# A change to a kernel

A Trainium2 kernel in raw Bass for eight cores. Each change is traced through the code before it is run; then its result is given, and at the end why.

## The inputs

From the reference program:

~~~python
kernel_name = 'mk_prb_d1_jaxref_1024_ee5abd'
def setup_inputs(seed: int = 0):
    np.random.seed(seed)
    _w = jnp.asarray
    def _L0_attn_setup():
        import jax, jax.numpy as jnp
        import numpy as np
        E = 1024
        H = 16
        D = E // H
        K = 17
        SCALE = D ** (-0.5)
        MAX_DIST = float(K // 2)
        MASK_PENALTY = 10000.0
        def _ln(x, g, b, eps=1e-05):
            mu = jnp.mean(x, axis=-1, keepdims=True)
            var = jnp.mean(jnp.square(x - mu), axis=-1, keepdims=True)
            return (x - mu) * jax.lax.rsqrt(var + eps) * g + b
        key = jax.random.key(seed)
        ks = jax.random.split(key, 6)
        def s(k, shape, std):
            return jax.random.normal(k, shape, jnp.float32) * std
        return {'x': jax.random.normal(ks[0], (4, 2048, E), jnp.float32), 'Wq': s(ks[1], (E, E), E ** (-0.5)), 'Wkv': s(ks[2], (E, 2 * E), E ** (-0.5)), 'q_g': jnp.ones((D,), jnp.float32), 'q_b': jnp.zeros((D,), jnp.float32), 'k_g': jnp.ones((D,), jnp.float32), 'k_b': jnp.zeros((D,), jnp.float32), 'Wwin': s(ks[3], (E, 2 * H), 0.1 * E ** (-0.5)), 'bwin': jnp.zeros((2 * H,), jnp.float32), 'Wout': s(ks[4], (E, E), E ** (-0.5))}
    _L0_attn_in = _L0_attn_setup()
    def _L0_ffn_setup():
        import jax, jax.numpy as jnp
        import numpy as np
        MANT_BITS = 8
        _PWL_X = jnp.linspace(-4.0, 4.0, 33, dtype=jnp.float32)
        _PWL_Y = 0.5 * _PWL_X * (1.0 + jax.lax.erf(_PWL_X / jnp.sqrt(jnp.float32(2.0))))
        def float2fix(x, mantissa_bits):
            s = jnp.float32(2.0 ** mantissa_bits)
            q = jnp.round(x * s) / s
            return x + jax.lax.stop_gradient(q - x)
        def pwlin_gelu_basic(x, mantissa_bits_in, mantissa_bits_out):
            xq = float2fix(x, mantissa_bits_in)
            y = jnp.interp(xq, _PWL_X, _PWL_Y)
            y = jnp.where(xq > 4.0, xq, jnp.where(xq < -4.0, jnp.float32(0.0), y))
            return float2fix(y, mantissa_bits_out)
        key = jax.random.key(seed)
        k_x, k_w1, k_b1, k_w2, k_b2 = jax.random.split(key, 5)
        dim, ff_dim = (1024, 4096)
        B, S = (32, 512)
        sc1 = 1.0 / np.sqrt(dim)
        sc2 = 1.0 / np.sqrt(ff_dim)
        return {'x': jax.random.normal(k_x, (B, S, dim), dtype=jnp.float32), 'w1': jax.random.uniform(k_w1, (dim, ff_dim), jnp.float32, -sc1, sc1), 'b1': jax.random.uniform(k_b1, (ff_dim,), jnp.float32, -sc1, sc1), 'w2': jax.random.uniform(k_w2, (ff_dim, dim), jnp.float32, -sc2, sc2), 'b2': jax.random.uniform(k_b2, (dim,), jnp.float32, -sc2, sc2)}
    _L0_ffn_in = _L0_ffn_setup()
    _d = {
        "L0_attn_x": _L0_attn_in["x"],
        "L0_attn_Wq": _L0_attn_in["Wq"],
        "L0_attn_Wkv": _L0_attn_in["Wkv"],
        "L0_attn_q_g": _L0_attn_in["q_g"],
        "L0_attn_q_b": _L0_attn_in["q_b"],
        "L0_attn_k_g": _L0_attn_in["k_g"],
        "L0_attn_k_b": _L0_attn_in["k_b"],
        "L0_attn_Wwin": _L0_attn_in["Wwin"],
        "L0_attn_bwin": _L0_attn_in["bwin"],
        "L0_attn_Wout": _L0_attn_in["Wout"],
        "L0_ffn_w1": _L0_ffn_in["w1"],
        "L0_ffn_b1": _L0_ffn_in["b1"],
        "L0_ffn_w2": _L0_ffn_in["w2"],
        "L0_ffn_b2": _L0_ffn_in["b2"],
    }
    _x0 = _d["L0_attn_x"]
    _d["L0_attn_x"] = jax.random.normal(jax.random.fold_in(jax.random.key(seed), 1), (4, 4096, 1024), dtype=_x0.dtype)
    del _x0
    return _d
~~~

## The kernel

This version passes the check below. Parts that the changes do not touch are left out, as marked.

~~~python
import numpy as np
import ml_dtypes
from contextlib import ExitStack
import concourse.bass as bass
import concourse.mybir as mybir
from concourse.bass_utils import run_bass_kernel_spmd
F32 = mybir.dt.float32
BF16 = mybir.dt.bfloat16
I32 = mybir.dt.int32
I16 = mybir.dt.int16
AF = mybir.ActivationFunctionType
ALU = mybir.AluOpType
AX = mybir.AxisListType
B, L, E = 4, 4096, 1024
H, D = 16, 64
F = 4096
T = 2048
NT = 16
EC = 8
FC = 32
SEC = 512
WK = 48
# ... lines 23 to 27 left out
        self.sem, self.n = sem, 0
    def step(self, ins):
        ins.then_inc(self.sem, 1)
        self.n += 1
    def join(self, eng):
        eng.wait_ge(self.sem, self.n)
def build_nc():
# ... lines 35 to 54 left out
    v_s = nc.dram_tensor("v_s", [T + 16, E], BF16, kind="Internal").ap()
# ... lines 56 to 60 left out
    with ctx:
        def psalloc(name, shape, dt):
            return ctx.enter_context(nc.psum_tensor(name, shape, dt))
        def sem(name):
            return ctx.enter_context(nc.semaphore(name))
        def at(name, off, shape, dt):
            return nc.alloc_sbuf_tensor_at(name, shape, dt, offset=SB0 + off)
        XN, OT, QT, W1A, W1B, WORK, CONST = 0, 32768, 65536, 98304, 131072, 164096, 210176
        xnT = at("xnT", XN, [128, EC * T], BF16)
# ... lines 70 to 72 left out
        wq = at("wq", OT, [128, EC * E], BF16)
        wk = at("wk", OT + 16384, [128, EC * E], BF16)
        wv = at("wv", W1A, [128, EC * E], BF16)
        width = at("width", CONST, [128, NT * H], F32)
        nshp = at("nshp", CONST + 1024, [128, NT * H], F32)
        cI = at("cI", CONST + 2048, [128, 128], BF16)
        cR = at("cR", CONST + 2304, [128, WK], BF16)
# ... lines 80 to 82 left out
        PA = psalloc("PA", [128, 2048], F32)
        PT = psalloc("PT", [128, 2048], BF16)
        PB = psalloc("PB", [128, 1024], F32)
# ... lines 86 to 89 left out
        s_w = [sem("s_wq"), sem("s_wk"), sem("s_wv")]
# ... lines 91 to 94 left out
        g_raw = sem("g_raw")
        a_raw = sem("a_raw")
# ... lines 97 to 102 stand in the diff
        p_mm = sem("p_mm")
# ... lines 104 to 113 stand in the diff
        w_th = sem("w_th")
        c_vld = [sem("c_vld%d" % i) for i in range(3)]
        c_pad = sem("c_pad")
        c_arg = sem("c_arg")
        c_tanh = sem("c_tanh")
        c_sc = sem("c_sc")
        c_lg = sem("c_lg")
# ... lines 121 to 126 left out
        c_o = sem("c_o")
# ... lines 128 to 153 left out
        vraw, graw, araw = Raw(v_raw), Raw(g_raw), Raw(a_raw)
        NCONST = 8
        LO = W1A + 16384
        xr = [at("xr%d" % i, LO + 4096 * i, [128, E], F32) for i in range(3)]
        xn = [at("xn%d" % i, LO + 12288 + 2048 * i, [128, E], BF16) for i in range(2)]
# ... lines 159 to 165 stand in the diff
        bmean = [at("bmean%d" % i, SM + 512 + 128 * i, [128, 32], F32) for i in range(2)]
        bm2 = [at("bm2%d" % i, SM + 768 + 128 * i, [128, 32], F32) for i in range(2)]
        bvar = [at("bvar%d" % i, SM + 1024 + 128 * i, [128, 32], F32) for i in range(2)]
        bsd = [at("bsd%d" % i, SM + 1280 + 128 * i, [128, 32], F32) for i in range(2)]
        brs = [at("brs%d" % i, SM + 1536 + 128 * i, [128, 32], F32) for i in range(2)]
# ... lines 171 to 177 stand in the diff
        mskt = at("mskt", SM + 3200, [128, 16], F32)
        cep = at("cep", SM + 3264, [128, 1], F32)
        qgs = at("qgs", SM + 3296, [128, 1], F32)
        qbs = at("qbs", SM + 3328, [128, 1], F32)
# ... lines 182 to 222 stand in the diff
        def tslot(e):
            return PT[:, (e % 2) * 1024:(e % 2 + 1) * 1024]
        def heads(t, np_):
            return t[0:np_, :].rearrange("p (h d) -> p h d", d=D)
        with nc.Block(no_gpsimd_drain=True) as blk:
            @blk.sync
            def _(sync):
                def x_load(t):
                    if t >= 3:
                        sync.wait_ge(x_n, t - 2)
                    if t < NT:
# ... lines 234 to 255 stand in the diff
                             in_=Wq.rearrange("(kc p) j -> p kc j", p=128)).then_inc(s_w[0], 16)
                gp.dma_start(out=wk[:].rearrange("p (kc j) -> p kc j", j=E),
                             in_=Wkv.rearrange("(kc p) j -> p kc j", p=128)[:, :, 0:E]).then_inc(s_w[1], 16)
                gp.dma_start(out=wv[:].rearrange("p (kc j) -> p kc j", j=E),
                             in_=Wkv.rearrange("(kc p) j -> p kc j", p=128)[:, :, E:2 * E]).then_inc(s_w[2], 16)
                gp.dma_start(out=wwinb[:].rearrange("p (kc j) -> p kc j", j=2 * H),
                             in_=Wwin.rearrange("(kc p) j -> p kc j", p=128)).then_inc(s_wwin, 16)
                gp.memset(cg0[:], -48.0)
                gp.memset(cg1[:], -47.75)
# ... lines 265 to 273 stand in the diff
                    if b >= 1:
                        gp.dma_start(out=w2b[(b - 1) * 256:b * 256, :], in_=w2[(b - 1) * 256:b * 256, :]
                                     ).then_inc(s_w2b, 16)
            @blk.vector
            def _(v):
                def x_stats(t):
# ... lines 280 to 315 stand in the diff
                    v.scalar_tensor_tensor(bvar[b % 2][0:np_, 0:w], bssq[b % 2][0:np_, 0:w], 1.0 / D, m2,
                                           ALU.mult, ALU.subtract).then_inc(p_var, 1)
                def scale(b):
                    np_, w = (128, 32) if b < 16 else (16, 16)
                    v.wait_ge(p_sd, b + 1)
                    vraw.step(v.reciprocal(brs[b % 2][0:np_, 0:w], bsd[b % 2][0:np_, 0:w]))
                    vraw.join(v)
                    for k, u in enumerate(pair_units(b)):
# ... lines 324 to 367 stand in the diff
                v.tensor_tensor(kT[:].rearrange("p (kc t) -> p kc t", t=T + 16)[:, :, T + 8:T + 16],
                                htmp[:].rearrange("p (kc r) -> p kc r", r=16)[:, :, 8:16],
                                mskt[:, 8:16].unsqueeze(1).broadcast_to([128, EC, 8]), ALU.mult)
            @blk.scalar
            def _(a):
                def x_dev(t):
# ... lines 374 to 382 stand in the diff
                    if t < NT:
                        a.activation(xnT[:].rearrange("p (kc t) -> p kc t", t=T)[:, :, t * 128:(t + 1) * 128],
                                     tslot(e).rearrange("p (kc t) -> p kc t", t=128), AF.Copy).then_inc(t_cp, 1)
# ... lines 386 to 392 stand in the diff
                        a.activation(htmp[:], tslot(e)[:, 0:128], AF.Identity, bias=kbs[:], scale=kgs[:]
                                     ).then_inc(t_cp, 1)
                    elif p == 0:
                        a.activation(qT[:, t * E:(t + 1) * E], tslot(e), AF.Identity, bias=qbs[:], scale=qgs[:]
                                     ).then_inc(t_cp, 1)
                    else:
                        a.activation(kT[:].rearrange("p (kc t) -> p kc t", t=T + 16)[:, :, 8 + t * 128:136 + t * 128],
                                     tslot(e).rearrange("p (kc t) -> p kc t", t=128), AF.Identity, bias=kbs[:],
                                     scale=kgs[:]).then_inc(t_cp, 1)
                a.dma_start(out=cI[:], in_=ident).then_inc(s_id, 16)
                for dst, src in ((cR, Rmc), (qgs, qg2), (qbs, qb2), (kgs, kg2), (kbs, kb2),
                                 (b1s, b1c), (mskt, mskin), (bwb, bwin1)):
                    a.dma_start(out=dst[:], in_=src).then_inc(s_const, 16)
# ... lines 406 to 455 stand in the diff
                    if e >= 2:
                        pe.wait_ge(t_cp, e - 1)
                    for kc in range(EC):
                        if np_ == 128:
                            ins = pe.transpose(tslot(e)[:, kc * 128:(kc + 1) * 128], src[:, kc * 128:(kc + 1) * 128], cI[:])
                        else:
                            ins = pe.transpose(tslot(e)[:, kc * 16:(kc + 1) * 16],
                                               src[0:16, kc * 128:(kc + 1) * 128], cI[0:16, 0:16])
                    ins.then_inc(t_tr, 1)
                def x_transposes(t):
                    pe.wait_ge(x_n, t + 1)
                    transposes(ev_x[t], xn[t % 2], rows_of(t))
# ... lines 468 to 485 stand in the diff
                                ins = pe.matmul(slot(i)[0:m, s * 512:(s + 1) * 512], lhs,
# ... lines 487 to 550 stand in the diff
                                     in_=Wout.rearrange("(kc p) j -> p kc j", p=128)[:, :, 0:512]
# ... lines 552 to 557 stand in the diff
                    if n < NT:
                        v.wait_ge(c_sc, n + 1)
# ... lines 560 to 567 stand in the diff
                        vraw.step(v.reduce_sum(sme[m % 2][:], hj(lg[m % 3]), AX.X))
                    if n < NT:
                        v.wait_ge(c_lg, n + 1)
# ... lines 571 to 574 left out
                    if n < NT:
                        vraw.join(v)
                        v.tensor_tensor(hj(lg[n % 3]), hj(lg[n % 3]), over_j(nmx[n % 2][:]), ALU.add).then_inc(c_sh, 1)
                    if m >= 0:
# ... lines 579 to 581 left out
                        v.tensor_tensor(
                            pn[m % 2][:].rearrange("p (c a j) -> p a c j", a=2, j=64)[:, :, :, 0:WK],
# ... lines 584 to 595 stand in the diff
                        a.activation(lg[n % 3][:], lg[n % 3][:], AF.Exp).then_inc(c_exp, 1)
                    n = it - 2
                    if 0 <= n < NT:
# ... lines 599 to 601 left out
                        a.activation(pt[n % 2][:], ptr(n), AF.Copy).then_inc(c_pt, 1)
                    n = it - 3
# ... lines 604 to 628 stand in the diff
                        if n >= 2:
                            pe.wait_ge(c_pt, n - 1)
                        for c in range(8):
                            ins = pe.transpose(ptr(n)[:, c * 128:(c + 1) * 128], pn[n % 2][:, c * 128:(c + 1) * 128],
                                               cI[:])
                        ins.then_inc(c_ptr, 1)
                    n = it - 3
                    if 0 <= n < NT:
# ... lines 637 to 640 left out
                        for ci in range(8):
                            for sub in range(4):
                                for par in range(2):
# ... lines 644 to 646 left out
                                    ins = pe.matmul(PB[p0:p0 + 64, q0:q0 + 32], vw[n % 3][p0:p0 + WK, v0:v0 + 64],
# ... lines 648 to 678 left out
        def ps1(g):
            return PB[:, (g % 2) * 512:(g % 2 + 1) * 512]
# ... lines 681 to 684 left out
        with nc.Block() as blk:
            @blk.sync
            def _(sync):
                def x_load(u):
                    if u >= 2:
                        sync.wait_ge(f_rst[u % 2], 16 * (u // 2))
                    sync.dma_start(out=xe[u % 2][:], in_=xm[rows(u % 16), (u // 16) * 512:(u // 16 + 1) * 512]
                                   ).then_inc(f_xld[u % 2], 16)
# ... lines 693 to 760 left out
            def _(pe):
                for s in range(NSEC + 1):
                    for i in range(FC):
                        if s < NSEC:
                            g = FC * s + i
                            if s == 0 and i % 4 == 0:
                                pe.wait_ge(f_w1ld[i // 4], 16)
# ... lines 768 to 774 stand in the diff
                            if i % 16 == 0:
                                pe.wait_ge(s_wo[i // 16], 16)
                            if i >= 2:
                                pe.wait_ge(f_silu, i - 1)
                            wo, tt = (woA, woB)[i // 16], i % 16
                            for kc in range(EC):
                                ins = pe.matmul(pso(i), oT[:, kc * T + tt * 128:kc * T + (tt + 1) * 128],
                                                wo[:, kc * 512:(kc + 1) * 512], start=(kc == 0), stop=(kc == EC - 1))
                            ins.then_inc(f_womm, 1)
# ... lines 784 to 793 left out
                        def step(r, fc, cc):
                            return pe.matmul(ps2(r), hid[(s - 1) % 2][:, (31 - fc) * 512 + r * 128:(31 - fc) * 512 + (r + 1) * 128],
                                             w2_of(cc)[:, (fc % 2) * 512:(fc % 2 + 1) * 512],
                                             start=(fc == 0), stop=(fc == FC - 1))
# ... lines 798 to 878 left out
            def _(a):
                a.wait_ge(f_b1, 1)
                for st in range(NG + 3):
# ... lines 882 to 905 left out
                    if 1 <= st <= 32:
# ... lines 907 to 910 left out
                        a.activation(att[u % 4][:], pso(u), AF.Tanh).then_inc(f_silu_t, 1)
# ... lines 912 to 915 left out
            @blk.gpsimd
# ... lines 917 to 923 stand in the diff
                    if 2 <= st < 34:
                        u = st - 2
                        gp.wait_ge(f_silu, u + 1)
                        gp.wait_ge(f_xld[u % 2], 16 * (u // 2 + 1))
                        gp.tensor_tensor(xe[u % 2][:], att[u % 4][:], xe[u % 2][:], ALU.add).then_inc(f_r, 1)
                    gp.wait_ge(f_act, g + 1)
                    gp.tensor_tensor(ghi[g % 3][:], ghi[g % 3][:], glo[g % 3][:], ALU.subtract).then_inc(f_dg, 1)
    return nc
def kernel(L0_attn_x, L0_attn_Wq, L0_attn_Wkv, L0_attn_q_g, L0_attn_q_b,
           L0_attn_k_g, L0_attn_k_b, L0_attn_Wwin, L0_attn_bwin, L0_attn_Wout,
           L0_ffn_w1, L0_ffn_b1, L0_ffn_w2, L0_ffn_b2):
    x = np.ascontiguousarray(np.asarray(L0_attn_x, dtype=np.float32))
    Wqv = np.ascontiguousarray(np.asarray(L0_attn_Wq, dtype=np.float32))
    Wkvv = np.ascontiguousarray(np.asarray(L0_attn_Wkv, dtype=np.float32))
    Wwinv = np.ascontiguousarray(np.asarray(L0_attn_Wwin, dtype=np.float32))
    Woutv = np.ascontiguousarray(np.asarray(L0_attn_Wout, dtype=np.float32))
    w1v = np.ascontiguousarray(np.asarray(L0_ffn_w1, dtype=np.float32))
    w2v = np.ascontiguousarray(np.asarray(L0_ffn_w2, dtype=np.float32))
    qg = np.asarray(L0_attn_q_g, np.float32)
# ... lines 943 to 985 left out
~~~

## The check

Each version is built for the chip and then run in the instruction-level simulator with its race detector on. The run must end, and the outputs must be finite and agree with the reference within bounds. A version can fail by a data race, a semaphore race, a deadlock, NaN or inf, wrong values, a read of memory that it has not written, or a refusal by the build. The simulator fills memory that was never written with NaN and refuses most reads of bytes that still belong to an earlier tile. The race detector takes semaphore waits and drains, with what follows from them, as order. Queue order serves between TensorE's matmuls and transposes, except in the row-tile case below; on another engine it does not order a compute instruction's write after an earlier compute instruction's read, whatever the distance. It also counts as data races, when nothing orders them, two engines on one PSUM bank and 32-partition quadrant, reads included; two matmuls from different row tiles of one tiling mode into one bank and quadrant; and two Pool instructions in which different Q7 cores both read or both write the same 16 partitions, the cores being counted from each operand's start partition. A wait on an engine's compute instruction covers its earlier compute instructions. Most reads of SBUF or PSUM bytes last written under another tensor's name are refused, padding included.

## Change 1, to the kernel above

~~~diff
--- before.py
+++ after.py
@@ -97,6 +97,7 @@
         x_ld = [sem("x_ld%d" % i) for i in range(3)]
         x_mv = sem("x_mv")
         x_sd = sem("x_sd")
+        x_bc = sem("x_bc")
         x_n = sem("x_n")
         t_tr = sem("t_tr")
         t_cp = sem("t_cp")
@@ -104,10 +105,15 @@
         p_silu = sem("p_silu")
         p_sq = sem("p_sq")
         p_ssq = sem("p_ssq")
+        p_mean = sem("p_mean")
         p_var = sem("p_var")
         p_sd = sem("p_sd")
         p_c = sem("p_c")
         p_n = sem("p_n")
+        v_mm = sem("v_mm")
+        v_th = sem("v_th")
+        v_out = sem("v_out")
+        v_halo = sem("v_halo")
         v_st = [sem("v_st0"), sem("v_st1")]
         w_mm = sem("w_mm")
         w_in = sem("w_in")
@@ -159,7 +165,7 @@
         sv = [at("sv%d" % i, WORK + 4096 * i, [128, E], F32) for i in range(4)]
         sq = [at("sq%d" % i, WORK + 16384 + 4096 * i, [128, E], F32) for i in range(2)]
         nb = [at("nb%d" % i, WORK + 24576 + 2048 * i, [128, E], BF16) for i in range(4)]
-        vst = [at("vst%d" % i, WORK + 32768 + 2048 * i, [128, E], BF16) for i in range(2)]
+        wtmp = at("wtmp", WORK + 32768, [128, E], F32)
         SM = WORK + 36864
         bsum = [at("bsum%d" % i, SM + 128 * i, [128, 32], F32) for i in range(2)]
         bssq = [at("bssq%d" % i, SM + 256 + 128 * i, [128, 32], F32) for i in range(2)]
@@ -171,7 +177,8 @@
         xst = [at("xst%d" % i, SM + 1792 + 64 * i, [128, 16], F32) for i in range(2)]
         xsd = [at("xsd%d" % i, SM + 1920 + 32 * i, [128, 1], F32) for i in range(2)]
         xrs = [at("xrs%d" % i, SM + 1984 + 32 * i, [128, 1], F32) for i in range(2)]
-        xnhf = at("xnhf", SM + 2048, [128, EC * 16], BF16)
+        xnb = [at("xnb%d" % i, SM + 2048 + 32 * i, [128, 1], F32) for i in range(2)]
+        xnhf = at("xnhf", WORK + 44544, [128, EC * 16], BF16)
         htmp = at("htmp", SM + 2304, [128, 128], BF16)
         wwinb = at("wwinb", SM + 2560, [128, EC * 2 * H], BF16)
         bwb = at("bwb", SM + 3072, [128, 2 * H], F32)
@@ -182,41 +189,31 @@
         kgs = at("kgs", SM + 3360, [128, 1], F32)
         kbs = at("kbs", SM + 3392, [128, 1], F32)
         cex = at("cex", SM + 3424, [128, 1], F32)
-        wtmp = sq[1]
-        NU = 50
-        def unit(i):
-            if i < 12:
-                return i // 4, i % 4
-            if i < 48:
-                return i % 3, i // 3
-            return i - 47, 16
-        def pair_end(b):
-            return 2 * b + 1 if b < 4 else (3 * b + 1 if b < 16 else 48)
-        ends = {pair_end(b): b for b in range(17)}
-        ln_of = {}
-        for i in range(NU):
-            if unit(i)[0] < 2:
-                ln_of[i] = len(ln_of)
+        units = [(0, t) for t in range(4)] + [(1, t) for t in range(4)]
+        units += [(p, t) for t in range(4, 15) for p in range(2)]
+        units += [(2, 0), (0, 15), (1, 15), (1, 16)]
+        NU = len(units)
+        UW = units.index((2, 0))
+        lns = [i for i in range(NU) if i != UW]
+        ln_of = {i: l for l, i in enumerate(lns)}
+        ends = {lns[min(2 * b + 1, 32)]: b for b in range(17)}
         def pair_units(b):
-            e = pair_end(b)
-            return [e] if b == 16 else [e - 1, e]
+            return lns[2 * b:2 * b + 2]
         def rows_of(t):
             return 128 if t < NT else 16
-        def due(i):
-            if i - 4 in ends:
-                return pair_units(ends[i - 4])[0]
-            if i - 5 in ends and ends[i - 5] < 16:
-                return pair_units(ends[i - 5])[1]
-            return None
+        due = {i: [] for i in range(NU + 6)}
+        for e, b in ends.items():
+            for k, u in enumerate(pair_units(b)):
+                due[e + 4 + k].append(u)
         ev_x = {t: t for t in range(4)}
         ev_n = {}
         n_ev = 4
-        for i in range(NU + 5):
-            if i % 3 == 1 and 4 <= (i + 2) // 3 <= 16:
-                ev_x[(i + 2) // 3] = n_ev
+        for i in range(NU + 6):
+            if i % 2 == 0 and 4 <= (i + 2) // 2 <= 16:
+                ev_x[(i + 2) // 2] = n_ev
                 n_ev += 1
-            if due(i) is not None:
-                ev_n[due(i)] = n_ev
+            for u in due[i]:
+                ev_n[u] = n_ev
                 n_ev += 1
         def slot(i):
             return (PA[:, 0:1024], PA[:, 1024:2048], PB[:, 0:1024])[i % 3]
@@ -234,22 +231,8 @@
                         sync.dma_start(out=xr[t % 3][:], in_=xm[t * 128:(t + 1) * 128, :]).then_inc(x_ld[t % 3], 16)
                     else:
                         sync.dma_start(out=xr[t % 3][0:16, :], in_=xh).then_inc(x_ld[t % 3], 16)
-                for t in range(7):
+                for t in range(17):
                     x_load(t)
-                for i in range(NU):
-                    p, t = unit(i)
-                    if i % 3 == 0 and 4 <= i // 3 + 1 <= 13:
-                        x_load(i // 3 + 4)
-                    if p == 2:
-                        vs = vst[t % 2]
-                        sync.wait_ge(p_silu, i + 1)
-                        if t < NT:
-                            sync.dma_start(out=v_s[8 + t * 128:8 + (t + 1) * 128, :], in_=vs[:]).then_inc(v_st[t % 2], 16)
-                        else:
-                            sync.dma_start(out=v_s[0:8, :], in_=vs[0:8, :]).then_inc(v_st[t % 2], 16)
-                            sync.dma_start(out=v_s[T + 8:T + 16, :], in_=vs[8:16, :]).then_inc(v_st[t % 2], 16)
-                sync.wait_ge(v_st[0], 16 * 10)
-                sync.wait_ge(v_st[1], 16 * 8)
             @blk.gpsimd
             def _(gp):
                 gp.dma_start(out=wq[:].rearrange("p (kc j) -> p kc j", j=E),
@@ -265,9 +248,9 @@
                 gp.memset(cex[:], 1e-5 / 65536.0)
                 gp.memset(cep[:], 1e-5).then_inc(s_set, 1)
                 for b in range(17):
-                    gp.wait_ge(p_var, b + 1)
+                    gp.wait_ge(p_mean, b + 1)
                     for k, u in enumerate(pair_units(b)):
-                        np_ = rows_of(unit(u)[1])
+                        np_ = rows_of(units[u][1])
                         s = heads(sv[ln_of[u] % 4], np_)
                         m = bmean[b % 2][0:np_, 16 * k:16 * k + 16]
                         gp.tensor_tensor(s, s, m.unsqueeze(2).broadcast_to([np_, H, D]), ALU.subtract).then_inc(p_c, 1)
@@ -280,36 +263,41 @@
                     np_ = rows_of(t)
                     xt, st = xr[t % 3][0:np_, :], xst[t % 2][0:np_, :]
                     v.wait_ge(x_ld[t % 3], 16 * (t // 3 + 1))
+                    if t >= 2:
+                        v.wait_ge(x_bc, t - 1)
                     v.bn_stats(st[:, 0:6], xt[:, 0:512])
                     vraw.step(v.bn_stats(st[:, 6:12], xt[:, 512:1024]))
                     vraw.join(v)
                     v.bn_aggr(st[:, 12:14], st[:, 0:12]).then_inc(x_mv, 1)
-                def x_norm(t):
+                def x_scale(t):
                     np_ = rows_of(t)
                     v.wait_ge(x_sd, t + 1)
+                    if t >= 2:
+                        v.wait_ge(x_n, t - 1)
                     vraw.step(v.reciprocal(xrs[t % 2][0:np_, :], xsd[t % 2][0:np_, :]))
-                    if t >= 2:
-                        v.wait_ge(t_tr, ev_x[t - 2] + 1)
                     vraw.join(v)
-                    v.tensor_scalar(xn[t % 2][0:np_, :], xr[t % 3][0:np_, :], xst[t % 2][0:np_, 12:13],
-                                    xrs[t % 2][0:np_, :], ALU.subtract, ALU.mult).then_inc(x_n, 1)
+                    v.scalar_tensor_tensor(xnb[t % 2][0:np_, :], xst[t % 2][0:np_, 12:13], -1.0, xrs[t % 2][0:np_, :],
+                                           ALU.mult, ALU.mult).then_inc(x_bc, 1)
                 def sums(i):
                     l = ln_of[i]
                     b = l // 2
-                    np_ = rows_of(unit(i)[1])
+                    np_ = rows_of(units[i][1])
                     k = 16 * (l % 2)
-                    v.wait_ge(p_silu, i + 1)
+                    v.wait_ge(p_silu, l + 1)
                     vraw.step(v.reduce_sum(bsum[b % 2][0:np_, k:k + 16], heads(sv[l % 4], np_), AX.X))
+                    if i in ends:
+                        w = k + 16
+                        if b >= 2:
+                            v.wait_ge(p_c, 2 * b - 2)
+                        vraw.join(v)
+                        v.tensor_scalar(bmean[b % 2][0:np_, 0:w], bsum[b % 2][0:np_, 0:w], 1.0 / D, None, ALU.mult
+                                        ).then_inc(p_mean, 1)
                     v.wait_ge(p_sq, l + 1)
                     v.reduce_sum(bssq[b % 2][0:np_, k:k + 16], heads(sq[l % 2], np_), AX.X).then_inc(p_ssq, 1)
                 def variance(b):
                     np_, w = (128, 32) if b < 16 else (16, 16)
                     me, m2 = bmean[b % 2][0:np_, 0:w], bm2[b % 2][0:np_, 0:w]
-                    if b >= 2:
-                        v.wait_ge(p_c, 2 * b - 2)
-                    vraw.join(v)
-                    vraw.step(v.tensor_scalar(me, bsum[b % 2][0:np_, 0:w], 1.0 / D, None, ALU.mult))
-                    vraw.join(v)
+                    v.wait_ge(p_mean, b + 1)
                     vraw.step(v.tensor_tensor(m2, me, me, ALU.mult))
                     vraw.join(v)
                     v.wait_ge(p_ssq, min(2 * b + 2, 33))
@@ -324,44 +312,46 @@
                         l = ln_of[u]
                         v.wait_ge(p_c, l + 1)
                         if l >= 4:
-                            v.wait_ge(t_tr, ev_n[pair_units((l - 4) // 2)[l % 2]] + 1)
+                            v.wait_ge(t_tr, ev_n[lns[l - 4]] + 1)
                         r = brs[b % 2][0:np_, 16 * k:16 * k + 16].unsqueeze(2).broadcast_to([np_, H, D])
                         v.tensor_tensor(heads(nb[l % 4], np_), heads(sv[l % 4], np_), r, ALU.mult).then_inc(p_n, 1)
                 x_stats(0)
                 x_stats(1)
-                x_norm(0)
+                x_scale(0)
+                x_scale(1)
                 x_stats(2)
-                x_norm(1)
                 x_stats(3)
-                x_norm(2)
-                x_norm(3)
+                x_scale(2)
+                x_scale(3)
                 v.wait_ge(s_const, 16 * NCONST)
                 v.tensor_scalar(qgs[:], qgs[:], 0.125, None, ALU.mult)
                 v.tensor_scalar(qbs[:], qbs[:], 0.125, None, ALU.mult)
                 v.tensor_scalar(b1s[:], b1s[:], 256.0, 12288.0, ALU.mult, ALU.add).then_inc(s_set, 1)
+                th = wtmp[:, 512:1024].rearrange("p (t w c a) -> p w t c a", t=NT, w=2, a=2)
                 for i in range(NU + 2):
-                    if i % 3 == 0 and 4 <= i // 3 + 1 <= 16:
-                        x_norm(i // 3 + 1)
+                    if i % 2 == 0 and 4 <= (i + 6) // 2 <= 16:
+                        x_stats((i + 6) // 2)
                     if i - 2 in ends:
                         scale(ends[i - 2])
-                    if i % 3 == 2 and 4 <= (i + 4) // 3 <= 16:
-                        x_stats((i + 4) // 3)
+                    if i == UW + 1:
+                        v.wait_ge(p_mm, UW + 1)
+                        v.scalar_tensor_tensor(wtmp[:, 0:512].rearrange("p (t w) -> p t w", w=2 * H),
+                                               slot(UW)[:, 0:512].rearrange("p (t w) -> p t w", w=2 * H), 1.0 / 256.0,
+                                               bwb[:].unsqueeze(1).broadcast_to([128, NT, 2 * H]), ALU.mult, ALU.add
+                                               ).then_inc(w_in, 1)
                     if i in ln_of:
                         sums(i)
                     if i in ends:
                         variance(ends[i])
-                v.wait_ge(w_mm, 1)
-                v.scalar_tensor_tensor(wtmp[:, 0:512].rearrange("p (t w) -> p t w", w=2 * H),
-                                       PB[:, 0:512].rearrange("p (t w) -> p t w", w=2 * H), 1.0 / 256.0,
-                                       bwb[:].unsqueeze(1).broadcast_to([128, NT, 2 * H]), ALU.mult, ALU.add
-                                       ).then_inc(w_in, 1)
-                th = wtmp[:, 512:1024].rearrange("p (t w c a) -> p w t c a", t=NT, w=2, a=2)
-                v.wait_ge(w_th, 1)
-                v.tensor_scalar(width[:].rearrange("p (t a c) -> p t c a", t=NT, a=2), th[:, 0], 4.0, 4.5,
-                                ALU.mult, ALU.add)
-                v.tensor_scalar(nshp[:].rearrange("p (t a c) -> p t c a", t=NT, a=2), th[:, 1], -2.375, -2.625,
-                                ALU.mult, ALU.add)
-                v.wait_ge(t_cp, ev_n[48] + 1)
+                    if i % 2 == 0 and 4 <= (i + 4) // 2 <= 16:
+                        x_scale((i + 4) // 2)
+                    if i == UW + 2:
+                        v.wait_ge(w_th, 1)
+                        v.tensor_scalar(width[:].rearrange("p (t a c) -> p t c a", t=NT, a=2), th[:, 0], 4.0, 4.5,
+                                        ALU.mult, ALU.add)
+                        v.tensor_scalar(nshp[:].rearrange("p (t a c) -> p t c a", t=NT, a=2), th[:, 1], -2.375, -2.625,
+                                        ALU.mult, ALU.add)
+                v.wait_ge(t_cp, ev_n[NU - 1] + 1)
                 v.tensor_tensor(kT[:].rearrange("p (kc t) -> p kc t", t=T + 16)[:, :, 0:8],
                                 htmp[:].rearrange("p (kc r) -> p kc r", r=16)[:, :, 0:8],
                                 mskt[:, 0:8].unsqueeze(1).broadcast_to([128, EC, 8]), ALU.mult)
@@ -374,9 +364,16 @@
                     np_ = rows_of(t)
                     a.wait_ge(x_mv, t + 1)
                     if t >= 2:
-                        a.wait_ge(x_n, t - 1)
+                        a.wait_ge(x_bc, t - 1)
                     a.activation(xsd[t % 2][0:np_, :], xst[t % 2][0:np_, 13:14], AF.Sqrt, bias=cex[0:np_, :],
                                  scale=1.0 / 65536.0).then_inc(x_sd, 1)
+                def x_norm(t):
+                    np_ = rows_of(t)
+                    a.wait_ge(x_bc, t + 1)
+                    if t >= 2:
+                        a.wait_ge(t_tr, ev_x[t - 2] + 1)
+                    a.activation(xn[t % 2][0:np_, :], xr[t % 3][0:np_, :], AF.Identity, bias=xnb[t % 2][0:np_, :],
+                                 scale=xrs[t % 2][0:np_, :]).then_inc(x_n, 1)
                 def x_out(t):
                     e = ev_x[t]
                     a.wait_ge(t_tr, e + 1)
@@ -386,7 +383,7 @@
                     else:
                         a.activation(xnhf[:], tslot(e)[:, 0:128], AF.Copy).then_inc(t_cp, 1)
                 def n_out(u):
-                    p, t = unit(u)
+                    p, t = units[u]
                     e = ev_n[u]
                     a.wait_ge(t_tr, e + 1)
                     if t == NT:
@@ -406,50 +403,50 @@
                 a.wait_ge(s_set, 1)
                 x_dev(0)
                 x_dev(1)
+                x_norm(0)
+                x_norm(1)
+                x_dev(2)
+                x_dev(3)
                 x_out(0)
-                x_dev(2)
                 x_out(1)
-                x_dev(3)
+                x_norm(2)
+                x_norm(3)
                 x_out(2)
                 x_out(3)
                 a.wait_ge(s_set, 2)
-                for i in range(NU + 5):
-                    if i < NU:
-                        p, t = unit(i)
-                        np_ = rows_of(t)
+                for i in range(NU + 6):
+                    if i % 2 == 1 and 4 <= (i + 3) // 2 <= 16:
+                        x_norm((i + 3) // 2)
+                    if i % 2 == 0 and 4 <= (i + 2) // 2 <= 16:
+                        x_out((i + 2) // 2)
+                    if i in ln_of:
+                        l = ln_of[i]
+                        np_ = rows_of(units[i][1])
                         a.wait_ge(p_mm, i + 1)
-                        if p < 2:
-                            l = ln_of[i]
-                            if l >= 4:
-                                a.wait_ge(p_n, l - 3)
-                            a.activation(sv[l % 4][0:np_, :], slot(i)[0:np_, :], AF.Silu, scale=1.0 / 256.0).then_inc(p_silu, 1)
-                            if l >= 2:
-                                a.wait_ge(p_ssq, l - 1)
-                            a.wait_ge(p_silu, i + 1)
-                            a.activation(sq[l % 2][0:np_, :], sv[l % 4][0:np_, :], AF.Square).then_inc(p_sq, 1)
-                        else:
-                            if t >= 2:
-                                a.wait_ge(v_st[t % 2], 16 * (t // 2))
-                            a.activation(vst[t % 2][0:np_, :].rearrange("p (a c d) -> p c a d", a=2, d=D),
-                                         slot(i)[0:np_, :].rearrange("p (c a d) -> p c a d", a=2, d=D),
-                                         AF.Silu, scale=1.0 / 256.0).then_inc(p_silu, 1)
-                    if i == NU:
+                        if l >= 4:
+                            a.wait_ge(p_n, l - 3)
+                        a.activation(sv[l % 4][0:np_, :], slot(i)[0:np_, :], AF.Silu, scale=1.0 / 256.0).then_inc(p_silu, 1)
+                        if l >= 2:
+                            a.wait_ge(p_ssq, l - 1)
+                        a.wait_ge(p_silu, l + 1)
+                        a.activation(sq[l % 2][0:np_, :], sv[l % 4][0:np_, :], AF.Square).then_inc(p_sq, 1)
+                    if i == UW + 1:
                         a.wait_ge(w_in, 1)
                         araw.step(a.activation(wtmp[:, 0:512], wtmp[:, 0:512], AF.Silu))
                         araw.join(a)
                         a.activation(wtmp[:, 512:1024], wtmp[:, 0:512], AF.Tanh, scale=0.5).then_inc(w_th, 1)
+                    for u in due[i]:
+                        n_out(u)
                     if i - 1 in ends:
                         b = ends[i - 1]
                         np_, w = (128, 32) if b < 16 else (16, 16)
                         a.wait_ge(p_var, b + 1)
+                        if b >= 2:
+                            a.wait_ge(p_n, 2 * b - 2)
                         a.activation(bsd[b % 2][0:np_, 0:w], bvar[b % 2][0:np_, 0:w], AF.Sqrt, bias=cep[0:np_, :],
                                      scale=1.0).then_inc(p_sd, 1)
-                    if i % 3 == 2 and 4 <= (i + 4) // 3 <= 16:
-                        x_dev((i + 4) // 3)
-                    if i % 3 == 1 and 4 <= (i + 2) // 3 <= 16:
-                        x_out((i + 2) // 3)
-                    if due(i) is not None:
-                        n_out(due(i))
+                    if i % 2 == 0 and 4 <= (i + 4) // 2 <= 16:
+                        x_dev((i + 4) // 2)
             @blk.tensor
             def _(pe):
                 def transposes(e, src, np_):
@@ -468,18 +465,21 @@
                 pe.wait_ge(s_id, 16)
                 for t in range(4):
                     x_transposes(t)
-                for i in range(NU + 5):
-                    if i % 3 == 1 and 4 <= (i + 2) // 3 <= 16:
-                        x_transposes((i + 2) // 3)
-                    if i < NU:
-                        p, t = unit(i)
-                        w = (wq, wk, wv)[p]
+                for i in range(NU + 6):
+                    if i % 2 == 0 and 4 <= (i + 2) // 2 <= 16:
+                        x_transposes((i + 2) // 2)
+                    if i < NU and i >= 3:
+                        if i - 3 == UW:
+                            pe.wait_ge(w_in, 1)
+                        else:
+                            pe.wait_ge(p_silu, ln_of[i - 3] + 1)
+                    if i in ln_of:
+                        p, t = units[i]
+                        w = (wq, wk)[p]
                         m = rows_of(t)
-                        if i in (0, 4, 8):
+                        if i in (0, 4):
                             pe.wait_ge(s_w[p], 16)
                         pe.wait_ge(t_cp, ev_x[t] + 1)
-                        if i >= 3:
-                            pe.wait_ge(p_silu, i - 2)
                         for kc in range(EC):
                             lhs = xnT[:, kc * T + t * 128:kc * T + (t + 1) * 128] if t < NT else xnhf[:, kc * 16:(kc + 1) * 16]
                             for s in range(2):
@@ -487,64 +487,85 @@
                                                 w[:, kc * E + s * 512:kc * E + (s + 1) * 512],
                                                 start=(kc == 0), stop=(kc == EC - 1))
                         ins.then_inc(p_mm, 1)
-                    if i == NU:
+                    if i == UW:
                         pe.wait_ge(s_wwin, 16)
-                        pe.wait_ge(p_silu, 48)
+                        pe.wait_ge(t_cp, ev_x[15] + 1)
                         for tt in range(NT):
                             for kc in range(EC):
-                                ins = pe.matmul(PB[:, tt * 32:(tt + 1) * 32], xnT[:, kc * T + tt * 128:kc * T + (tt + 1) * 128],
+                                ins = pe.matmul(slot(i)[:, tt * 32:(tt + 1) * 32], xnT[:, kc * T + tt * 128:kc * T + (tt + 1) * 128],
                                                 wwinb[:, kc * 32:(kc + 1) * 32], start=(kc == 0), stop=(kc == EC - 1))
-                        ins.then_inc(w_mm, 1)
-                    if due(i) is not None:
-                        u = due(i)
+                        ins.then_inc(p_mm, 1)
+                    for u in due[i]:
                         pe.wait_ge(p_n, ln_of[u] + 1)
-                        transposes(ev_n[u], nb[ln_of[u] % 4], rows_of(unit(u)[1]))
+                        transposes(ev_n[u], nb[ln_of[u] % 4], rows_of(units[u][1]))
         w1t = at("w1t", W1A, [128, EC * F], BF16)
         woA = at("woA", QT, [128, EC * 512], BF16)
+        W1POS = (2, 3, 0, 1, 4, 5, 6, 7)
         def w1_load(gp, q):
-            gp.dma_start(out=w1t[:, q * 4096:(q + 1) * 4096].rearrange("p (kc f) -> p kc f", f=512),
+            gp.dma_start(out=w1t[:, W1POS[q] * 4096:(W1POS[q] + 1) * 4096].rearrange("p (kc f) -> p kc f", f=512),
                          in_=w1.rearrange("(kc p) f -> p kc f", p=128)[:, :, q * 512:(q + 1) * 512]
                          ).then_inc(f_w1ld[q], 16)
         vw = [at("vw%d" % i, WORK + 4096 * i, [128, 2048], BF16) for i in range(3)]
-        dm = [at("dm%d" % i, WORK + 12288 + 3072 * i, [128, 768], F32) for i in range(3)]
-        lg = [at("lg%d" % i, WORK + 21504 + 3072 * i, [128, 768], F32) for i in range(3)]
-        pn = [at("pn%d" % i, WORK + 30720 + 2048 * i, [128, 1024], BF16) for i in range(2)]
-        pt = [at("pt%d" % i, WORK + 34816 + 2048 * i, [128, 1024], BF16) for i in range(2)]
-        nmx = [at("nmx%d" % i, WORK + 38912 + 64 * i, [128, H], F32) for i in range(2)]
-        sme = [at("sme%d" % i, WORK + 39040 + 64 * i, [128, H], F32) for i in range(2)]
-        rsm = [at("rsm%d" % i, WORK + 39168 + 64 * i, [128, H], F32) for i in range(2)]
+        dm = [at("dm%d" % i, WORK + 12288 + 3072 * i, [128, 768], F32) for i in range(2)]
+        lg = [at("lg%d" % i, WORK + 18432 + 3072 * i, [128, 768], F32) for i in range(3)]
+        pn = [at("pn%d" % i, WORK + 27648 + 2048 * i, [128, 1024], BF16) for i in range(2)]
+        pt = [at("pt%d" % i, WORK + 31744 + 2048 * i, [128, 1024], BF16) for i in range(2)]
+        nmx = [at("nmx%d" % i, WORK + 35840 + 64 * i, [128, H], F32) for i in range(2)]
+        sme = [at("sme%d" % i, WORK + 35968 + 64 * i, [128, H], F32) for i in range(2)]
+        rsm = [at("rsm%d" % i, WORK + 36096 + 64 * i, [128, H], F32) for i in range(2)]
+        vst = [at("vst%d" % i, WORK + 36224 + 2048 * i, [128, E], BF16) for i in range(2)]
+        vth = at("vth", WORK + 40320, [128, E], F32)
+        pv = PA[:, 1024:2048]
+        scores = PA[:, 0:1024]
         def hj(t):
             return t[:].rearrange("p (h j) -> p h j", j=WK)
         def over_j(t):
             return t.unsqueeze(2).broadcast_to([128, H, WK])
-        def scores(n):
-            return PA[:, (n % 2) * 1024:(n % 2 + 1) * 1024]
         def ptr(n):
             return PT[:, (n % 2) * 1024:(n % 2 + 1) * 1024]
         with nc.Block() as blk:
             @blk.sync
             def _(sync):
-                for n in range(NT):
+                def v_stored(x):
+                    if x == 0:
+                        sync.wait_ge(v_halo, 32)
+                    else:
+                        sync.wait_ge(v_st[x % 2], 16 * ((x + 1) // 2))
+                def v_load(n):
                     if n >= 3:
                         sync.wait_ge(c_av, n - 2)
                     for a in range(2):
                         sync.dma_start(out=vw[n % 3][64 * a:64 * a + WK, :].rearrange("p (s d) -> p s d", s=4),
                                        in_=bass.AP(v_s.tensor, n * 128 * E + a * 512, [[E, WK], [32 * E, 4], [1, 512]])
                                        ).then_inc(c_vld[n % 3], 16)
+                for x in range(NT + 1):
+                    sync.wait_ge(v_out, x + 1)
+                    if x == 0:
+                        sync.dma_start(out=v_s[0:8, :], in_=vst[0][0:8, :]).then_inc(v_halo, 16)
+                        sync.dma_start(out=v_s[T + 8:T + 16, :], in_=vst[0][8:16, :]).then_inc(v_halo, 16)
+                    else:
+                        sync.dma_start(out=v_s[8 + (x - 1) * 128:8 + x * 128, :], in_=vst[x % 2][:]).then_inc(v_st[x % 2], 16)
+                    if x == 2:
+                        v_stored(0)
+                        v_stored(1)
+                    if x >= 2:
+                        v_stored(x)
+                        v_load(x - 2)
+                v_load(NT - 1)
             @blk.gpsimd
             def _(gp):
                 for i in range(2):
                     gp.memset(pn[i][:], 0.0).then_inc(c_pad, 1)
                 for n in range(NT):
-                    if n >= 3:
-                        gp.wait_ge(c_lg, n - 2)
+                    if n >= 2:
+                        gp.wait_ge(c_lg, n - 1)
                     hs = slice(n * H, (n + 1) * H)
-                    graw.step(gp.tensor_tensor(hj(dm[n % 3]), cR[:].unsqueeze(1).broadcast_to([128, H, WK]),
+                    graw.step(gp.tensor_tensor(hj(dm[n % 2]), cR[:].unsqueeze(1).broadcast_to([128, H, WK]),
                                                over_j(width[:, hs]), ALU.subtract))
                     graw.join(gp)
-                    gp.tensor_tensor(hj(dm[n % 3]), hj(dm[n % 3]), over_j(nshp[:, hs]), ALU.mult).then_inc(c_arg, 1)
-                    if n in (1, 3, 5, 7):
-                        w1_load(gp, n // 2)
+                    gp.tensor_tensor(hj(dm[n % 2]), hj(dm[n % 2]), over_j(nshp[:, hs]), ALU.mult).then_inc(c_arg, 1)
+                    if n in (2, 5):
+                        w1_load(gp, n // 3)
                     if n == 8:
                         gp.wait_ge(c_sc, 4)
                         gp.dma_start(out=woA[:].rearrange("p (kc j) -> p kc j", j=512),
@@ -552,6 +573,19 @@
                                      ).then_inc(s_wo[0], 16)
             @blk.vector
             def _(v):
+                def v_silu(x):
+                    np_ = 128 if x else 16
+                    v.wait_ge(v_th, x + 1)
+                    if x == 2:
+                        v.wait_ge(v_halo, 32)
+                    elif x > 2:
+                        v.wait_ge(v_st[x % 2], 16 * ((x - 1) // 2))
+                    v.scalar_tensor_tensor(vst[x % 2][0:np_, :].rearrange("p (a c d) -> p c a d", a=2, d=D),
+                                           vth[0:np_, :].rearrange("p (c a d) -> p c a d", a=2, d=D), 1.0,
+                                           pv[0:np_, :].rearrange("p (c a d) -> p c a d", a=2, d=D),
+                                           ALU.add, ALU.mult).then_inc(v_out, 1)
+                for x in range(3):
+                    v_silu(x)
                 v.wait_ge(c_pad, 2)
                 for it in range(NT + 1):
                     n, m = it, it - 1
@@ -560,8 +594,8 @@
                         v.wait_ge(c_tanh, n + 1)
                         if n >= 3:
                             v.wait_ge(c_pn, n - 2)
-                        v.scalar_tensor_tensor(hj(lg[n % 3]), hj(dm[n % 3]), 5e3,
-                                               scores(n).rearrange("p (h j) -> p h j", j=64)[:, :, 0:WK],
+                        v.scalar_tensor_tensor(hj(lg[n % 3]), hj(dm[n % 2]), 5e3,
+                                               scores.rearrange("p (h j) -> p h j", j=64)[:, :, 0:WK],
                                                ALU.mult, ALU.add).then_inc(c_lg, 1)
                     if m >= 0:
                         v.wait_ge(c_exp, m + 1)
@@ -584,12 +618,24 @@
                             lg[m % 3][:].rearrange("p (a c j) -> p a c j", a=2, j=WK),
                             rsm[m % 2][:].rearrange("p (a c) -> p a c", a=2).unsqueeze(3).broadcast_to([128, 2, 8, WK]),
                             ALU.mult).then_inc(c_pn, 1)
+                    if it + 3 <= NT:
+                        v_silu(it + 3)
             @blk.scalar
             def _(a):
+                def v_tanh(x):
+                    np_ = 128 if x else 16
+                    a.wait_ge(v_mm, x + 1)
+                    if x >= 1:
+                        a.wait_ge(v_out, x)
+                    a.activation(vth[0:np_, :], pv[0:np_, :], AF.Tanh, scale=1.0 / 512.0).then_inc(v_th, 1)
+                for x in range(3):
+                    v_tanh(x)
                 for it in range(NT + 3):
                     if it < NT:
                         a.wait_ge(c_arg, it + 1)
-                        a.activation(dm[it % 3][:], dm[it % 3][:], AF.Tanh).then_inc(c_tanh, 1)
+                        a.activation(dm[it % 2][:], dm[it % 2][:], AF.Tanh).then_inc(c_tanh, 1)
+                    if it + 3 <= NT:
+                        v_tanh(it + 3)
                     n = it - 1
                     if 0 <= n < NT:
                         a.wait_ge(c_sh, n + 1)
@@ -604,25 +650,41 @@
                     if 0 <= n < NT:
                         a.wait_ge(c_av, n + 1)
                         a.activation(oT[:].rearrange("p (kc t) -> p kc t", t=T)[:, :, n * 128:(n + 1) * 128],
-                                     PB[:, 0:1024].rearrange("p (kc t) -> p kc t", t=128), AF.Copy, scale=0.5).then_inc(c_o, 1)
+                                     PB[:, 0:1024].rearrange("p (kc t) -> p kc t", t=128), AF.Copy, scale=0.5 / 512.0).then_inc(c_o, 1)
             @blk.tensor
             def _(pe):
+                def v_unit(x):
+                    m = 128 if x else 16
+                    if x >= 1:
+                        pe.wait_ge(v_out, x)
+                    for kc in range(EC):
+                        lhs = xnT[:, kc * T + (x - 1) * 128:kc * T + x * 128] if x else xnhf[:, kc * 16:(kc + 1) * 16]
+                        for s in range(2):
+                            ins = pe.matmul(pv[0:m, s * 512:(s + 1) * 512], lhs,
+                                            wv[:, kc * E + s * 512:kc * E + (s + 1) * 512],
+                                            start=(kc == 0), stop=(kc == EC - 1))
+                    ins.then_inc(v_mm, 1)
+                pe.wait_ge(s_w[2], 16)
+                for x in range(3):
+                    v_unit(x)
                 for it in range(NT + 3):
                     n = it
                     if n < NT:
-                        if n >= 2:
-                            pe.wait_ge(c_lg, n - 1)
+                        if n >= 1:
+                            pe.wait_ge(c_lg, n)
                         for c in range(8):
                             for sub in range(4):
                                 for par in range(2):
                                     q0 = n * E + c * 128 + 32 * sub
                                     k0 = c * (T + 16) + n * 128 + 32 * sub
                                     p0 = 64 * par
-                                    ins = pe.matmul(scores(n)[32 * sub:32 * sub + 32,
+                                    ins = pe.matmul(scores[32 * sub:32 * sub + 32,
                                                               par * 512 + c * 64:par * 512 + c * 64 + WK],
                                                     qT[p0:p0 + 64, q0:q0 + 32], kT[p0:p0 + 64, k0:k0 + WK],
                                                     start=True, stop=True)
                         ins.then_inc(c_sc, 1)
+                    if it + 3 <= NT:
+                        v_unit(it + 3)
                     n = it - 2
                     if 0 <= n < NT:
                         pe.wait_ge(c_pn, n + 1)
@@ -768,7 +830,7 @@
                             if g >= 2:
                                 pe.wait_ge(f_hm, g - 1)
                             for kc in range(EC):
-                                ins = pe.matmul(ps1(g), w1t[:, (i // 4) * 4096 + kc * 512 + (i % 4) * 128:(i // 4) * 4096 + kc * 512 + (i % 4 + 1) * 128],
+                                ins = pe.matmul(ps1(g), w1t[:, W1POS[i // 4] * 4096 + kc * 512 + (i % 4) * 128:W1POS[i // 4] * 4096 + kc * 512 + (i % 4 + 1) * 128],
                                                 xnT[:, kc * T + s * SEC:kc * T + (s + 1) * SEC], start=(kc == 0), stop=(kc == EC - 1))
                             ins.then_inc(f_w1mm, 1)
                         if s == 0:
@@ -917,7 +979,7 @@
             def _(gp):
                 gp.dma_start(out=woB[:].rearrange("p (kc j) -> p kc j", j=512),
                              in_=Wout.rearrange("(kc p) j -> p kc j", p=128)[:, :, 512:1024]).then_inc(s_wo[1], 16)
-                for q in range(4, 8):
+                for q in range(2, 8):
                     w1_load(gp, q)
                 for st in range(NG):
                     g = st
~~~

### Trace

**Step 1. The hunks.**
- Semaphores: adds x_bc, p_mean, v_mm, v_th, v_out, v_halo.
- SBUF, block one: vst leaves it, wtmp takes WORK+32768, xnb takes SM+2048, xnhf moves to WORK+44544.
- Schedule: 34 units without the V projection, new `lns`, `ends`, `due`, `ev_x`, `ev_n`.
- sync: 17 x loads, no V stores.
- gpsimd: the mean subtraction waits on p_mean instead of p_var.
- vector: x_stats/x_scale, mean inside `sums`, width work at UW+1 and UW+2.
- scalar: x_norm arrives, V silu leaves.
- tensor: slot waits, UW matmuls.
- Block two: V projection in PA[:,1024:2048], one scores buffer, two dm, vst/vth, v_s stores and loads.
- w1 goes through W1POS; q 0 and 1 load in block two, 2 to 7 in block three.

**Step 2. SBUF placement.** wtmp ends at 32768+4096 = 36864 = SM. nb ends at 24576+8192 = 32768. xnb ends at SM+2112, below htmp. In block two rsm ends at 36224, vst at 40320, vth at 44416; xnhf holds 44544 to 44800, and WORK has 210176-164096 = 46080 bytes. xnhf is written by `a.activation(xnhf[:], ...)` in block one and nothing printed overlays it. Placement holds.

**Step 3. Unit tables.** There are 4+4+22 = 30 units, then UW = 30, then 31, 32, 33. `lns` has 33 entries. ends gives 1→0, 3→1, ..., 29→14, 32→15, 33→16. due[37] holds units 32 and 33 and has room, since NU+6 = 40. Transposes and copies both take x first and then due, so ev numbers match on PE and ACT.

**Step 4. x path.** x_stats(4) runs at i=2, x_dev(4) at the end of ACT i=4, x_scale(4) at the end of vector i=4, x_norm(4) at ACT i=5, x_transposes(4) at PE i=6. Last trip: 26, 28, 28, 29, 30. xst reuse waits x_bc t-1; xsd reuse waits x_bc; xrs and xnb reuse waits x_n t-1; xn reuse waits t_tr; xr reuse waits x_n t-2. The bias -mean·rs gives the same normalised value. All reuse is covered by a completion wait.

**Step 5. Does the UW unit stall?** PE at i=30 writes slot 0 after p_silu of unit 27 and increments p_mm to 31. Vector at i=31 waits 31 and increments w_in; before it scale(14) needs p_sd 15, which ACT issues at the end of i=30. ACT waits w_in at i=31 after silu(31). PE at i=33 waits w_in before reusing the slot. No cycle appears.

**Step 6. Pair statistics on the vector queue.** bsum is read by the mean operation, and `variance` waits p_mean before a later write. bmean reuse waits p_c 2b-2. bssq and bvar reuse follow scale(b)'s p_sd wait, which runs at e+2 before pair b+2 starts. brs reuse is covered because ACT waits p_n 2b-2 before bsd. These are ordered.

**Step 7. Who else touches sv when gpsimd subtracts?** The old gpsimd wait was p_var, and p_var came after `v.wait_ge(p_ssq, min(2 * b + 2, 33))`, so after p_sq of both units. The new one is `gp.wait_ge(p_mean, b + 1)`, followed by the in-place `gp.tensor_tensor(s, s, m..., ALU.subtract)`.

In `sums(i)` the order for the ending unit is: wait p_silu l+1, reduce bsum, join, the mean with `.then_inc(p_mean, 1)`, and only after that `v.wait_ge(p_sq, l + 1)`.

ACT on unit l writes sv[l%4], increments p_silu, waits `p_silu, l + 1`, then reads sv[l%4] in `a.activation(sq[l % 2]..., sv[l % 4]..., AF.Square).then_inc(p_sq, 1)`.

First trip, b=0: l=0 is unit 0, l=1 is unit 1. Vector sums(0) waits p_sq 1, so Square on sv[0] is finished before p_mean reaches 1. Gpsimd's k=0 subtraction is safe.

For l=1, p_silu 2 releases both the vector reduction and ACT's Square. p_mean becomes 1 after the reduction and mean. Gpsimd then does k=0 on sv[0] and k=1 on sv[1]. Does any wait on gpsimd cover Square(1)? The loop is printed whole: the p_mean wait, two slices, the subtraction, and from b=1 on the w2b DMA. It has no p_sq, p_ssq or p_var wait. Square(1) comes after the p_silu increment on ACT, so the p_silu chain does not cover it.

Middle trip, b=8: units l=16 and 17, with the subtraction on sv[1] and Square(17) unordered. Does a later ACT instruction release gpsimd indirectly? p_mean 9 rests on p_silu 18, incremented by the silu before Square(17), and on p_sq 17 only; nothing newer. Last trip, b=16: only l=32, its sole unit, has the same gap on sv[0], partitions 0 to 15.

This is a write by Pool on bytes being read by ACT with nothing between, in all 17 pairs. In time, the Square usually runs during the reduction, so values may come out right; the order still does not exist.

**Step 8. Block two, V projection.** pv is PA banks 2 and 3, scores banks 0 and 1. v_unit(x) waits v_out x, v_tanh waits v_mm x+1 and v_out x, v_silu waits v_th x+1. vst reuse: x=2 waits v_halo 32, x=5 waits v_st[1] 32, matching store 3. v_load(n) runs at x=n+2 after stores n+1 and n+2; its last row is n·128+143, while store n+2 reaches n·128+263 and v_load(15) has the halo rows. Sync at x needs c_av x-4. The arithmetic (1+tanh(z/2))·256z = 512·silu agrees with scale 0.5/512.

**Step 9. v_silu's operands.** It is a scalar_tensor_tensor with one PSUM input, which is legal. Its output has three free dims (8, 2, 64). The printed uses before it have two. The Trainium skill, in its page on DVE scalar operands, says the layout with three 3-D patterns carries no immediates, and this instruction needs one. Which layout this opcode uses is not stated, so a refusal stays possible but unproven.

**Step 10. Score and weight reuse.** scores(n) waits c_lg n; dm reuse waits c_lg n-1. w1 q 0 and 1 land at positions 2 and 3, the old xr and xn bytes; wv at positions 0 and 1 is overwritten only in block three. The PE reads through the same W1POS. Closed.

**Step 11. Weighing.** The forecast is a data race in block one: Pool's in-place subtraction against ACT's Square on the second unit of each pair, missing its order on every schedule. The build doubt of step 9 ranks second, since it would strike earlier but rests on an unstated layout.

Verdict before the run: it fails with a data race (chance of passing: 8 in 100).

### Result

The version was refused by the build.

~~~text
AssertionError: scalar_tensor_tensor: out lowers to [[1024, 16], [64, 8], [512, 2], [1, 64]], which has 3 free dimensions of more than one element; the compiler back end takes at most two besides the partition dimension (contiguous dimensions merge: slice or rearrange the operand so that they do, or issue one scalar_tensor_tensor per outer index) (the compiler back end: "ScalarTensorTensor instruction requires 2D or 3D inputs")
  line 1019, in kernel: _CACHE["nc"] = build_nc()
  line 574, in build_nc: @blk.vector
  line 588, in _: v_silu(x)
  line 583, in v_silu: v.scalar_tensor_tensor(vst[x % 2][0:np_, :].rearrange("p (a c d) -> p c a d", a=2, d=D),
~~~

## Trying a fix

Step 9 found the three free dimensions, here [64, 8], [512, 2], [1, 64] of v_silu's output; at most two are taken. Splitting by a leaves two and keeps the fused tanh arithmetic. Step 7's race, hidden by this refusal, is mended too: Pool must wait for p_sq of both units.

~~~diff
--- before.py
+++ after.py
@@ -250,4 +250,5 @@
                 for b in range(17):
                     gp.wait_ge(p_mean, b + 1)
+                    gp.wait_ge(p_sq, min(2 * b + 2, 33))
                     for k, u in enumerate(pair_units(b)):
                         np_ = rows_of(units[u][1])
@@ -581,8 +582,11 @@
                     elif x > 2:
                         v.wait_ge(v_st[x % 2], 16 * ((x - 1) // 2))
-                    v.scalar_tensor_tensor(vst[x % 2][0:np_, :].rearrange("p (a c d) -> p c a d", a=2, d=D),
-                                           vth[0:np_, :].rearrange("p (c a d) -> p c a d", a=2, d=D), 1.0,
-                                           pv[0:np_, :].rearrange("p (c a d) -> p c a d", a=2, d=D),
-                                           ALU.add, ALU.mult).then_inc(v_out, 1)
+                    for h in range(2):
+                        ins = v.scalar_tensor_tensor(
+                            vst[x % 2][0:np_, h * 512:(h + 1) * 512].rearrange("p (c d) -> p c d", d=D),
+                            vth[0:np_, :].rearrange("p (c a d) -> p c a d", a=2, d=D)[:, :, h, :], 1.0,
+                            pv[0:np_, :].rearrange("p (c a d) -> p c a d", a=2, d=D)[:, :, h, :],
+                            ALU.add, ALU.mult)
+                    ins.then_inc(v_out, 1)
                 for x in range(3):
                     v_silu(x)
~~~

Each half writes 512 contiguous columns and reads [128, 8], [1, 64]. The second half alone raises v_out, and its completion covers the first, so the 17 counts stand. The p_sq wait puts both Squares before the subtraction; no Square depends on its own pair's p_c, so no cycle arises. The remaining risk lies in a conflict with left-out lines or in another order that the refusal hid; it weighs less than the closed waits. Chance of passing: 82 in 100.

The patched version passed the check.

The run confirms both edits together; the build accepts the split. No run showed the race or tested the p_sq line alone, and the patched version was not run on a chip. The patch cures the refusal. Its wait is wider than needed: the first subtraction also waits for the second Square, giving up that overlap. "Both Squares" is false for b=16, which has one. The second vector instruction per V unit is the split's price.

## Why change 1 failed

The rule comes from the message: `scalar_tensor_tensor` takes at most two free dimensions of more than one element, counted after contiguous ones merge.

The output view of `vst` does not merge. Its row holds a, c, d with steps 512, 64 and 1, and is walked as c, a, d. Merging a with d needs an a step of 64, and it is 512. Merging c with a needs a c step of 1024, and it is 64. The inputs `vth` and `pv`, viewed `"p (c a d) -> p c a d"`, keep memory order and merge to one run, so the output alone decides.

The passing kernel wrote the same view with `a.activation(vst[t % 2]...`, an ACT instruction and not this opcode.

Fixing a as `h` removes one dimension from the output: its 512 columns become one run. Each input keeps two dimensions, with a c step of 128 and a d step of 1.

On a chip. The build refuses this version, so no program exists and nothing reaches a chip.

The trace in hindsight. Step 9 went wrong in its closing. It found the three free dimensions "(8, 2, 64)", noted that the printed uses had two (those that write `bvar` and `xnb` have one), turned to a skill page on immediates, although the passing kernel already gives this opcode one in the `bvar` use, and then left the refusal "possible but unproven". It did not check whether the output merges. Step 11 then put a race first, although a refusal precedes any run.

Step 7's race stands by the code, but no run showed it: `gp.wait_ge(p_mean, b + 1)` does not cover the pair's last Square, where the old p_var wait did through p_ssq. The patched version closes it with `gp.wait_ge(p_sq, min(2 * b + 2, 33))`. Recounted, the unit tables, the x path and the v_s rows in steps 3, 4 and 8 hold.

To carry over. When a permuted write moves from an activation to `scalar_tensor_tensor`, merge the steps of each operand and count the free dimensions left: more than two is refused by the build, ahead of any race found elsewhere.
